# A change to a kernel

A Trainium2 kernel in raw Bass. Each change is traced through the code before it is run; then its result is given, and at the end why.

## The inputs

From the reference program:

~~~python
kernel_name = 'mk_metaformer_d4_conv_nchw256_r4_7f0809'
~~~

The reference program's inputs, by name, type and shape:

~~~text
x: float32 [8, 64, 32, 32]
L0_conv_w_qkv: float32 [768, 64]
L0_conv_w_out: float32 [64, 256]
L0_conv_b_out: float32 [64]
L0_ffn_Wg: float32 [64, 8]
L0_ffn_bg: float32 [8]
L0_ffn_W1: float32 [8, 64, 256]
L0_ffn_b1: float32 [8, 256]
L0_ffn_W2: float32 [8, 256, 64]
L0_ffn_b2: float32 [8, 64]
L1_conv_W: float32 [64, 64]
L1_conv_b: float32 [64]
L1_ffn_gate_w: float32 [64, 8]
L1_ffn_gate_b: float32 [8]
L1_ffn_W1: float32 [8, 64, 128]
L1_ffn_b1: float32 [8, 128]
L1_ffn_W2: float32 [8, 128, 64]
L1_ffn_b2: float32 [8, 64]
L2_conv_ln_w: float32 [64]
L2_conv_ln_b: float32 [64]
L2_conv_skip_scale: float32 [1]
L2_conv_proj_w: float32 [64, 64]
L2_conv_proj_b: float32 [64]
L2_conv_W_in: float32 [8, 66]
L2_conv_conv_w: float32 [48, 1, 3]
L2_conv_conv_b: float32 [48]
L2_conv_dt_bias: float32 [2]
L2_conv_A_log: float32 [2]
L2_conv_D: float32 [2]
L2_conv_rms_w: float32 [16]
L2_conv_W_out: float32 [16, 8]
L2_ffn_Wg: float32 [64, 8]
L2_ffn_bg: float32 [8]
L2_ffn_W1: float32 [8, 64, 256]
L2_ffn_b1: float32 [8, 256]
L2_ffn_W2: float32 [8, 256, 64]
L2_ffn_b2: float32 [8, 64]
L3_conv_w_reduce: float32 [64, 64]
L3_conv_w_span: float32 [9, 64]
L3_conv_gamma: float32 [64]
L3_conv_beta: float32 [64]
L3_ffn_Wr: float32 [64, 8]
L3_ffn_br: float32 [8]
L3_ffn_ln_g: float32 [8, 64]
L3_ffn_ln_b: float32 [8, 64]
L3_ffn_W1: float32 [8, 64, 256]
L3_ffn_b1: float32 [8, 256]
L3_ffn_W2: float32 [8, 256, 64]
L3_ffn_b2: float32 [8, 64]
~~~

## The kernel

This version passes the check below. Parts that the changes do not touch are left out, as marked.

~~~python
from contextlib import ExitStack
import numpy as np
import concourse.bass as bass
from concourse import mybir
FP32 = mybir.dt.float32
I32 = mybir.dt.int32
BF16 = mybir.dt.bfloat16
ALU = mybir.AluOpType
ACT = mybir.ActivationFunctionType
AX = mybir.AxisListType
B, C, S = 8, 64, 1024
R = 2
P = R * C
Q = B // R
T = 512
NT = Q * S // T
E = 8
# ... lines 18 to 21 left out
SPLIT, DM, DIN, DST, NH, HD = 8, 8, 16, 16, 2, 8
CHUNK = 32
NCH = S // CHUNK
SQ4 = P // CHUNK
UNITS4 = 2 * NH
PARTS = 3
# ... lines 28 to 31 left out
TAPS = 3
# ... lines 33 to 37 left out
LN_EPS = 1e-5
ARENA_N = 23600
CREDIT = 4
HIDDEN = {"L0": 2, "L1": 1, "L2": 2, "L3": 2}
def columns():
    sizes = [("ident", P), ("center", P), ("mean64", P), ("ones64", P), ("m_avg", C),
             ("pairs", P), ("heads", P), ("rank", E), ("eps5", 1), ("eps6", 1), ("eps10", 1), ("eps11", 1),
             ("l0_wkT", 256), ("l0_wvT", 256), ("l0_wq", 128), ("l0_woT", 128), ("l0_bo", 1),
             ("l1_wT", C), ("l1_b", C)]
    for name, blocks in HIDDEN.items():
# ... lines 48 to 54 stand in the diff
    at, out = 0, {}
    for name, n in sizes:
        out[name] = (at, n)
# ... lines 58 to 60 left out
class Count:
    def __init__(self, sem):
        self.sem, self.base = sem, 0
    def at(self, n):
        return n + self.base
class Chain:
    def __init__(self, eng, count, start=0):
        self.eng, self.count, self.start, self.n = eng, count, start, 0
# ... lines 69 to 72 left out
def build(nc, x_dram, w_dram, seg_dram, out_dram):
    ctx = ExitStack()
    with ctx:
# ... lines 76 to 78 left out
        def count(name):
            counts.append(Count(ctx.enter_context(nc.semaphore(name))))
            return counts[-1]
# ... lines 82 to 84 left out
        ARENA = sb("ARENA", [P, ARENA_N])
# ... lines 86 to 88 left out
        acc_dram = nc.dram_tensor("scratch_acc", (PARTS, P, S), BF16, kind="Internal").ap()
        eac_dram = nc.dram_tensor("scratch_eac", (P, S), FP32, kind="Internal").ap()
        end_dram = nc.dram_tensor("scratch_end", (P, NCH), FP32, kind="Internal").ap()
        gate_dram = nc.dram_tensor("scratch_g", (len(HIDDEN), NT, R, E, T), FP32, kind="Internal").ap()
        PS = ctx.enter_context(nc.psum_tensor("PS", [P, 8, T], FP32))
        def w(name, lo=0, hi=None, rows=slice(None)):
            at, n = COLS[name]
            return W[rows, at + lo:at + (n if hi is None else hi)]
# ... lines 97 to 105 left out
            def take(self, *shape):
                n = int(np.prod(shape))
                ap = self.room[:, self.used:self.used + n]
                self.used += n
                assert self.used <= self.room.shape[1], self.used
                if len(shape) == 2:
                    ap = ap.rearrange("p (a b) -> p a b", b=shape[1])
                if len(shape) == 3:
                    ap = ap.rearrange("p (a b c) -> p a b c", b=shape[1], c=shape[2])
                return ap
        ROUTED = slice(ARENA_N - Q * S, ARENA_N)
        loaded = count("loaded")
        loaded_rest = count("loaded_rest")
        FIRST = COLS["L0_wg"][0]
# ... lines 120 to 125 stand in the diff
        ln_inverted = count("ln_inverted")
        ln_normed = count("ln_normed")
# ... lines 128 to 178 left out
        c_exp = count("c_exp")
        c_gram = count("c_gram")
        c_lateral = count("c_lateral")
# ... lines 182 to 185 left out
        c_in_x = [count(f"c_in_x{k}") for k in range(2)]
        c_kept = count("c_kept")
        c_kept_b = count("c_kept_b")
        c_kept_c = count("c_kept_c")
# ... lines 190 to 196 stand in the diff
        o_gain = count("o_gain")
        c_mixed = count("c_mixed")
# ... lines 199 to 203 left out
        c_summed = count("c_summed")
        c_xd = count("c_xd")
        c_xs = count("c_xs")
# ... lines 207 to 214 left out
        m_acc = count("m_acc")
        m_bent = count("m_bent")
        m_kept = count("m_kept")
# ... lines 218 to 247 left out
        with nc.Block() as block:
            @block.sync
            def _(sp):
                xv = x_dram.rearrange("(q r) c s -> (r c) q s", r=R)
                for r in range(R):
                    src = x_dram.rearrange("(q r) c s -> r c q s", r=R)[r]
                    sp.dma_start(X[half(r), :].rearrange("c (q s) -> c q s", q=Q), src).then_inc(loaded.sem, 16)
                sp.dma_start(W[:, 0:FIRST], w_dram[:, 0:FIRST]).then_inc(loaded.sem, 16)
                sp.dma_start(W[:, FIRST:], w_dram[:, FIRST:]).then_inc(loaded_rest.sem, 16)
                sp.wait_ge(loaded.sem, CREDIT + 48)
            @block.gpsimd
            def _(pool):
                for c in counts:
                    pool.sem_inc(c.sem, CREDIT)
        for c in counts:
            c.base = CREDIT
        loaded.base += 48
        def tile(buf, t):
# ... lines 266 to 320 stand in the diff
            SQ, LOG, INV, LOG2, INV2 = (a.take(FLY, T) for _ in range(5))
            assert a.used <= ROUTED.start
            with nc.Block() as block:
                @block.tensor
                def _(pe):
                    with pe.Fori(0, NT // FLY) as i:
                        for k in range(FLY):
                            pe.wait_ge(ln_twice.sem, ln_twice.at(i * FLY + (k + 1 - FLY)))
                            nc.tensor.matmul(PS[:, k, :], w("center"), tile(src, i * FLY + k),
                                             start=True, stop=True).then_inc(ln_centered.sem, 1)
                        for k in range(FLY):
                            pe.wait_ge(ln_squared.sem, ln_squared.at(i * FLY + (k + 1)))
                            nc.tensor.matmul(PS[:, FLY + k, :], w("mean64"), SQ[:, k, :],
                                             start=True, stop=True).then_inc(ln_varied.sem, 1)
                @block.scalar
                def _(act):
                    act.preload_act_table_set(LN_EXP)
                    with act.Fori(0, NT // FLY) as i:
                        for k in range(FLY):
                            act.wait_ge(ln_centered.sem, ln_centered.at(i * FLY + (k + 1)))
                            nc.scalar.activation(SQ[:, k, :], PS[:, k, :], ACT.Square)\
                                .then_inc(ln_squared.sem, 1)
                        for k in range(FLY):
# ... lines 344 to 346 left out
                            nc.scalar.activation(LOG2[:, k, :], PS[:, FLY + k, :], ACT.Ln, bias=w("eps10"),
                                                 scale=1.0 + LN_EPS).then_inc(ln_log.sem, 1)
# ... lines 349 to 354 left out
                def _(dve):
                    with dve.Fori(0, NT // FLY) as i:
                        for k in range(FLY):
                            t = i * FLY + k
                            dve.wait_ge(ln_inverted.sem, ln_inverted.at(t * 2 + 2))
                            nc.vector.tensor_tensor(tile(once, t), PS[:, k, :], INV[:, k, :], ALU.mult)\
                                .then_inc(ln_normed.sem, 1)
                            nc.vector.tensor_tensor(tile(twice, t), PS[:, k, :], INV2[:, k, :], ALU.mult)\
                                .then_inc(ln_twice.sem, 1)
# ... lines 364 to 367 left out
        def experts(layer, over_all=False, norms=1, router=None):
            blocks = HIDDEN[layer]
            NB = E * blocks
            NORMS = norms
            renorm = norms == 2
            G = T // TOK
            GR = G * R
            a = Arena()
            XS, H = a.take(2, T), a.take(4, R * T)
# ... lines 377 to 379 left out
            WB, TMP, SUM = a.take(2, E, T), a.take(2, T), a.take(2, T)
            RT = a.take(2, T)
            gates = gate_dram[sorted(HIDDEN).index(layer)]
            SQ, CEN, VAR, INV, NEWT = (a.take(T) if norms else None for _ in range(5))
            L, M, SC, S1, S2, GATE = (a.take(GR, E) for _ in range(6))
            EX, EY = a.take(GR, E + 1), a.take(GR, E + 1)
# ... lines 386 to 444 left out
                def _(pool):
                    def tile_of(t, k):
                        for e in range(1, E):
                            pool.wait_ge(e_scaled.sem, e_scaled.at(t * E + (e + 1)))
                            if e > 1:
                                pool.wait_ge(e_added.sem, e_added.at(t * (E - 1) + (e - 1)))
                            nc.gpsimd.tensor_tensor(SUM[:, k, :], SUM[:, k, :], TMP[:, e % 2, :], ALU.add)\
                                .then_inc(e_added.sem, 1)
                    with pool.Fori(0, NT // 2) as i:
                        for k in range(2):
                            tile_of(i * 2 + k, k)
# ... lines 456 to 458 left out
                    def center(p, k, n):
                        if n:
                            pe.wait_ge(g_taken.sem, g_taken.at(p + 1))
                        else:
                            pe.wait_ge(g_rows.sem, g_rows.at(p))
                        mm(PS[:, SIDE, :], w("center"), XS[:, k, :] if n else tile(X, p),
                           start=True, stop=True).then_inc(ln_centered.sem, 1)
                    def vary(p, k, n):
                        pe.wait_ge(ln_squared.sem, ln_squared.at(p * NORMS + (n + 1)))
                        mm(PS[:, SIDE, :], w("mean64"), SQ, start=True, stop=True).then_inc(ln_varied.sem, 1)
# ... lines 469 to 545 left out
                    def square(p, n):
                        act.wait_ge(ln_taken.sem, ln_taken.at(p * (2 * NORMS) + (2 * n + 1)))
                        f(SQ, CEN, ACT.Square).then_inc(ln_squared.sem, 1)
# ... lines 549 to 722 left out
        def linear_attention():
            a = Arena()
            XIN, PC, PT, XT = a.take(2, S), a.take(2, S), a.take(R, JS, 2 * P), a.take(JS, R, C)
            NM, SUM, GT, CT = a.take(2 * R), a.take(2 * R), a.take(2 * P), a.take(2 * R, P)
# ... lines 727 to 732 left out
                def _(sp):
                    for k in range(2):
                        sp.dma_start(XIN[:, k, :], XN[:, k * S:(k + 1) * S]).then_inc(a_input[k].sem, 16)
                    with sp.Fori(0, Q // 2 - 1) as i:
                        for k in range(2):
                            sp.wait_ge(a_out.sem, a_out.at((i * 2 + k + 1) * 2))
                            sp.dma_start(XIN[:, k, :], XN[:, bass.ds(i * (2 * S) + (k + 2) * S, S)])\
                                .then_inc(a_input[k].sem, 16)
                    sp.wait_ge(loaded_rest.sem, loaded_rest.at(16))
# ... lines 742 to 882 left out
        def similarity():
            a = Arena()
            XS, XH = a.take(2, S), a.take(2, S)
            SQ, RN = a.take(S), a.take(S)
            TT = [a.take(R, JS, C) for _ in range(2)]
            RL, R2 = a.take(R, S), a.take(R, S)
            NB = JS * R
# ... lines 890 to 905 left out
                def _(sp):
                    for k in range(2):
                        sp.dma_start(XS[:, k, :], XN[:, k * S:(k + 1) * S]).then_inc(s_input[k].sem, 16)
                    with sp.Fori(0, Q // 2 - 1) as i:
                        for k in range(2):
                            sp.wait_ge(s_unit.sem, s_unit.at(i * 2 + (k + 1)))
                            sp.dma_start(XS[:, k, :], XN[:, bass.ds(i * (2 * S) + (k + 2) * S, S)])\
                                .then_inc(s_input[k].sem, 16)
# ... lines 914 to 1010 left out
        XBC = [ARENA[:, at:at + 5 * S].rearrange("p (k s) -> p k s", k=5)
               for at in (SCAN_AT + 5 * S, SCAN_AT)]
        ENDS = ARENA[:, ARENA_N - B * NH * NCH:].rearrange("p (b h j) -> p b h j", b=B, h=NH)
# ... lines 1014 to 1017 left out
        QUADS = [slice(g * CHUNK, (g + 1) * CHUNK) for g in range(SQ4)]
# ... lines 1019 to 1026 left out
        def load_ends(sp):
            for g in range(SQ4):
                for s2 in range(2):
                    rows = end_dram[QUADS[g], :].rearrange("(b s h) j -> s b h j", b=B, h=NH)[s2]
# ... lines 1031 to 1039 left out
        def load_growth(sp, b):
            for g in range(SQ4):
                lo = g * CHUNK + b * UNITS4
                src = eac_dram[lo:lo + UNITS4, :].unsqueeze(1).to_broadcast([UNITS4, HD, S])
                sp.dma_start(XBC[b % 2][QUADS[g], 3, :], src).then_inc(c_in_e[b % 2].sem, 16)
        def load_segments(sp, b):
            k = b % 2
            acc = acc_dram.rearrange("k (g b u) s -> k b g u s", g=SQ4, b=B)
            for part in range(PARTS):
                lo = SEG_DYN + part * SQ4
                sp.dma_start(MOVE[lo:lo + SQ4, :, k * S:(k + 1) * S], acc[part, b]).then_inc(c_in_s[k].sem, 16)
                for j in range(SQ4):
                    lo = SEG_AT + (part * SQ4 + j) * UNITS4
                    src = acc[part, b].rearrange("g u (n j t) -> j u n g t", j=SQ4, t=CHUNK)[j]
# ... lines 1054 to 1062 left out
        def mamba_project():
            a = Arena()
            OUT, WC = a.take(4, S), a.take(3 * TAPS, P)
            ABS, EXPA, LN1, POS, A = a.take(S), a.take(S), a.take(S), a.take(S), a.take(1)
            DT, ACC_DT, RESET, TAIL, EAC = a.take(S), a.take(S), a.take(S), a.take(S), a.take(S)
            REST, ENDS = a.take(S), a.take(NCH)
            PART = a.take(PARTS, S // 2).rearrange("p k s -> p (k s)").bitcast(BF16)\
                .rearrange("p (k s) -> p k s", k=PARTS)
            DTT, DDT = ROWS[:, 0:S], ROWS[:, S:2 * S]
            assert a.used <= SCAN_AT + 5 * S
            def chunks(v):
                return v.rearrange("p (j t) -> p j t", t=CHUNK)
            KINDS = (1, 2, 0, 3)
            NK, NU = len(KINDS), len(KINDS) * R
            with nc.Block() as block:
# ... lines 1078 to 1090 stand in the diff
                                n = u * R + r
# ... lines 1092 to 1097 stand in the diff
                            load_growth(sp, 0)
                        if q == 2:
                            for k in range(4):
                                sp.wait_ge(m_stored[k].sem, m_stored[k].at(NU // 4 * 16))
                            load_xbc(sp, 0)
                            load_z(sp, 0)
                    for k in range(4):
                        sp.wait_ge(m_stored[k].sem, m_stored[k].at(Q * NU // 4 * 16))
                @block.gpsimd
                def _(pool):
                    nc.gpsimd.memset(RESET, 1.0).then_inc(m_reset.sem, 1)
                    pool.wait_ge(m_reset.sem, m_reset.at(1))
                    nc.gpsimd.memset(chunks(RESET)[:, :, 0:1], 0.0).then_inc(m_reset.sem, 1)
                @block.tensor
                def _(pe):
                    mm = nc.tensor.matmul
# ... lines 1114 to 1137 left out
                def _(act):
# ... lines 1139 to 1152 left out
                    with act.Fori(0, Q) as q:
                        for u, k in enumerate(KINDS):
                            for r in range(R):
# ... lines 1156 to 1160 left out
                                f(OUT[:, n % 4, :], PS[:, at:at + 2, :].rearrange("p a b -> p (a b)"), ACT.Silu,
                                  bias=w("m_cb", k - 1, k) if k else 0.0).then_inc(m_silu.sem, 1)
                @block.vector
                def _(dve):
# ... lines 1165 to 1172 left out
                    step(v.tensor_scalar(POS, PS[:, 4:6, :].rearrange("p a b -> p (a b)"), w("m_dtb"), 0.0,
                                         ALU.add, ALU.max))
# ... lines 1175 to 1194 left out
                    dve.sem_inc(m_acc.sem, 1)
# ... lines 1196 to 1201 left out
        def fold_gain(dve):
            v, width = nc.vector, HIDDEN["L3"] * 128
            dve.wait_ge(f_shift.sem, f_shift.at(1))
            v.tensor_tensor(w("L3_b1"), w("L3_b1"), PS[:, 0, 0:E * HIDDEN["L3"]], ALU.add).then_inc(f_done.sem, 1)
# ... lines 1206 to 1208 left out
        def mamba_scan():
            a = Arena()
            NB = S // P
# ... lines 1212 to 1218 stand in the diff
            DECAY = a.take(2, NB * DIN, SQ4 + 1)
            GAIN, STATE = a.take(2, DIN * (SQ4 + 1)), a.take(2, DIN * (SQ4 + 1))
# ... lines 1221 to 1225 left out
            SEG, GRAM, MIX, OWN, PAST = 0, 1, 3, 5, 6
            def pieces(v):
                return v.rearrange("p (j u q) -> p j u q", u=UNITS4, q=HD)
            def cells(v):
                return v.rearrange("p (c j) -> p c j", j=SQ4 + 1)
            def whole(t):
                b, n = divmod(t, NB)
                return b, b % 2, slice(n * P, (n + 1) * P)
            with nc.Block() as block:
                @block.sync
                def _(sp):
                    load_scan(sp, 1)
                    for b in range(B):
                        if b + 2 < B:
                            sp.wait_ge(c_seg.sem, c_seg.at((b + 1) * NB))
# ... lines 1241 to 1247 stand in the diff
                        sp.dma_start(yt_dram[b], OUT[:, b % 2, :]).then_inc(c_stored[b % 2].sem, 16)
                        if b + 2 < B:
# ... lines 1250 to 1254 left out
                def _(pool):
                    def early(t):
                        b, k, now = whole(t)
# ... lines 1258 to 1263 left out
                        nc.gpsimd.tensor_copy(BS[:, t % 2, :], XBC[k][:, 1, now]).then_inc(c_kept_b.sem, 1)
# ... lines 1265 to 1268 left out
                        nc.gpsimd.tensor_tensor(pieces(XS[:, t % 2, :]), pieces(XT[:, n, :]),
                                                DDT[:, n * SQ4:(n + 1) * SQ4, b, :].unsqueeze(3)
                                                .to_broadcast([P, SQ4, UNITS4, HD]), ALU.mult).then_inc(c_xs.sem, 1)
                    def weigh(t):
                        b, k, now = whole(t)
                        n = t % NB
                        pool.wait_ge(c_mixed.sem, c_mixed.at(t + 1))
                        places = XD[:, t % 2].rearrange("p j (u c) -> p j u c", c=CHUNK + HD)
                        nc.gpsimd.tensor_tensor(places[:, :, :, 0:HD], pieces(XT[:, n, :]),
                                                DTT[:, n * SQ4:(n + 1) * SQ4, b, :].unsqueeze(3)
                                                .to_broadcast([P, SQ4, UNITS4, HD]), ALU.mult).then_inc(c_xd.sem, 1)
                    def keep_c(t):
                        b, k, now = whole(t)
# ... lines 1282 to 1288 stand in the diff
                        pool.wait_ge(c_past_mm.sem, c_past_mm.at(t + 1))
                        nc.gpsimd.tensor_tensor(SX[:, t % 2, :, :].rearrange("p j (s c) -> p s c j", s=2),
                                                cells(STATE[:, t % 2, :])[:, :, 0:SQ4].unsqueeze(1)
                                                .to_broadcast([P, 2, DIN, SQ4]),
                                                w("m_own").unsqueeze(2).unsqueeze(3).to_broadcast([P, 2, DIN, SQ4]),
                                                ALU.mult).then_inc(c_carryx.sem, 1)
                    def spread(b):
                        if b > 1:
                            pool.wait_ge(c_carried.sem, c_carried.at((b - 1) * NB))
                        for h in range(NH):
                            out = DECAY[:, b % 2, :].rearrange("p (n h q) j -> p h n q j", h=NH, q=HD)[:, h]
                            nc.gpsimd.tensor_copy(out[:, :, :, 1:],
                                                  ENDS[:, b, h, :].rearrange("p (n j) -> p n j", j=SQ4).unsqueeze(2)
                                                  .to_broadcast([P, NB, HD, SQ4])).then_inc(c_decay.sem, 1)
                    def gate(t):
                        b, k, now = whole(t)
                        if t % NB == 0:
                            pool.wait_ge(c_in_z[k].sem, c_in_z[k].at((b // 2 + 1) * 16))
# ... lines 1307 to 1316 stand in the diff
                        if t:
                            mask(t - 1)
                        if t + 1 < STEPS:
# ... lines 1320 to 1333 left out
                def _(act):
                    f = nc.scalar.activation
                    act.preload_act_table_set(LN_EXP)
                    def expand(t):
                        b, k, now = whole(t)
# ... lines 1339 to 1345 left out
                    def bend(t):
                        act.wait_ge(c_seg.sem, c_seg.at(t + 1))
                        if t > 1:
                            act.wait_ge(c_kept.sem, c_kept.at(t - 1))
                        f(L[:, t % 2, :], PS[:, SEG, :], ACT.Exp).then_inc(c_exp.sem, 1)
                    def take(t):
                        act.wait_ge(c_states.sem, c_states.at(t + 1))
                        if t > 1:
                            act.wait_ge(c_carried.sem, c_carried.at(t - 1))
# ... lines 1355 to 1376 stand in the diff
                    def turn(t):
                        b, k, now = whole(t)
                        if t % NB == 0:
                            dve.wait_ge(c_in_b[k].sem, c_in_b[k].at((b // 2 + 1) * 16))
                            dve.wait_ge(c_in_x[k].sem, c_in_x[k].at((b // 2 + 1) * 16))
# ... lines 1382 to 1386 left out
                        v.transpose(ARENA[:, at:at + 2 * gap].rearrange("p (k s) -> p k s", k=2)[:, :, 0:P],
                                    XBC[k][:, 1::-1, now]).then_inc(c_turned.sem, 1)
                    def carry(t):
                        b, n = divmod(t, NB)
                        state = PS[:, OWN, 0:P].rearrange("p (j s c) -> p s c j", s=2, c=DIN)
                        gain = cells(GAIN[:, t % 2, :])
# ... lines 1393 to 1399 left out
                        v.scalar_tensor_tensor(gain[:, :, 1:], state[:, 1], w("m_own", 1, 2), gain[:, :, 1:],
                                               ALU.mult, ALU.add).then_inc(c_taken.sem, 1)
# ... lines 1402 to 1406 left out
                        dve.wait_ge(c_taken.sem, c_taken.at(t + 1))
                        v.tensor_tensor_scan(STATE[:, t % 2, :],
                                             DECAY[:, b % 2, n * DIN:(n + 1) * DIN, :].rearrange("p c j -> p (c j)"),
                                             GAIN[:, t % 2, :], 0.0, ALU.mult, ALU.add).then_inc(c_carried.sem, 1)
                    def keep(t):
                        k = t % 2
                        dve.wait_ge(c_exp.sem, c_exp.at(t + 1))
                        dve.wait_ge(c_gram.sem, c_gram.at(t + 1))
                        dve.wait_ge(c_mixed.sem, c_mixed.at(t + 1))
                        v.tensor_tensor(M[:, k, :].rearrange("p (s h t) -> p s h t", s=2, h=NH),
                                        L[:, k, :].rearrange("p (s h t) -> p s h t", s=2, h=NH),
                                        PS[:, GRAM + k, 0:2 * P].rearrange("p (s t) -> p s t", s=2)
                                        .unsqueeze(2).to_broadcast([P, 2, NH, P]), ALU.mult).then_inc(c_kept.sem, 1)
                    def total(t):
                        b, k, now = whole(t)
                        if t % NB == 0:
                            dve.wait_ge(c_in_e[k].sem, c_in_e[k].at((b // 2 + 1) * (SQ4 * 16)))
                            if b > 1:
                                dve.wait_ge(c_stored[k].sem, c_stored[k].at(b // 2 * 16))
                        dve.wait_ge(c_past_mm.sem, c_past_mm.at(t + 3))
# ... lines 1427 to 1437 stand in the diff
                        if t + 1 < STEPS:
                            turn(t + 1)
                        carry(t)
                        keep(t)
                    for t in range(STEPS - 3, STEPS):
# ... lines 1443 to 1445 left out
                def _(pe):
                    mm = nc.tensor.matmul
# ... lines 1448 to 1451 left out
                    def gram(k):
                        for t in SLOTS:
                            for g in QUADS:
                                last = mm(PS[g, GRAM + k, 0:2 * P].rearrange("p (s t) -> p s t", s=2)[:, :, t],
                                          BS[g, k, t], CE[g, k, :, t], start=True, stop=True)
                        last.then_inc(c_gram.sem, 1)
                    def states(k):
                        for t in SLOTS:
                            for g in QUADS:
                                last = mm(PS[g, OWN, t], BT[g, 1 - k, t], XS[g, k, t], start=True, stop=True)
                        last.then_inc(c_states.sem, 1)
                    def past(k):
                        for j, t in enumerate(SLOTS):
                            for g in QUADS:
# ... lines 1466 to 1491 stand in the diff
                                past(k)
                                mix(k)
                    pe.wait_ge(c_kept.sem, c_kept.at(STEPS))
                    pe.wait_ge(c_kept_c.sem, c_kept_c.at(STEPS))
                    pe.wait_ge(c_summed.sem, c_summed.at(STEPS - 2))
# ... lines 1497 to 1500 left out
        def mamba_gate():
            a = Arena()
            G, SQ = a.take(2, R, S), a.take(2, R, S)
# ... lines 1504 to 1507 left out
            with nc.Block() as block:
                @block.sync
                def _(sp):
                    for q in range(Q):
                        if q > 1:
                            sp.wait_ge(o_squared.sem, o_squared.at((q - 1) * R))
                            sp.wait_ge(o_out.sem, o_out.at(q - 1))
                        for r in range(R):
                            sp.dma_start(G[:, q % 2, r, :], yt_dram[q * R + r]).then_inc(o_input[q % 2].sem, 16)
                @block.tensor
                def _(pe):
                    mm = nc.tensor.matmul
# ... lines 1520 to 1545 left out
                def _(act):
                    f = nc.scalar.activation
                    act.preload_act_table_set(LN_EXP)
                    def square(q):
                        k = q % 2
                        act.wait_ge(o_input[k].sem, o_input[k].at((q // 2 + 1) * (R * 16)))
                        if q > 1:
                            act.wait_ge(o_mean.sem, o_mean.at(q - 1))
                        for r in range(R):
                            f(SQ[:, k, r, :], G[:, k, r, :], ACT.Square).then_inc(o_squared.sem, 1)
# ... lines 1556 to 1581 left out
        def mamba_output():
            FLY = 4
            with nc.Block() as block:
                @block.tensor
                def _(pe):
                    with pe.Fori(0, NT // FLY) as i:
                        for k in range(FLY):
                            t = i * FLY + k
                            pe.wait_ge(p_done.sem, p_done.at(t + 1 - FLY))
                            nc.tensor.matmul(PS[:, k, :], w("m_proj"), tile(XN, t), start=True, stop=True)\
                                .then_inc(p_out.sem, 1)
                @block.vector
                def _(dve):
                    with dve.Fori(0, NT // FLY) as i:
                        for k in range(FLY):
                            t = i * FLY + k
                            dve.wait_ge(p_out.sem, p_out.at(t + 1))
                            nc.vector.scalar_tensor_tensor(tile(X, t), PS[:, k, :], w("m_projb"), tile(X, t),
                                                           ALU.add, ALU.add).then_inc(p_done.sem, 1)
        def involution():
            a = Arena()
            RR, RN = a.take(Q * S), a.take(Q * S)
            XP = a.take(2, PAD * PAD).rearrange("p k (a b) -> p k a b", b=PAD)
            TMP, SUM, OSUM, OTMP = a.take(5, T), a.take(2, T), a.take(T), a.take(T)
            TOTAL, NEGM, SS, SD, SCALE, SHIFT, VAR = (a.take(1) for _ in range(7))
# ... lines 1607 to 1609 left out
                def _(pe):
                    mm = nc.tensor.matmul
                    for t in range(NT):
                        last = mm(PS[:, t, :], w("i_wr"), XN[:, t * T:(t + 1) * T], start=True, stop=True)
                    last.then_inc(b_reduced.sem, 1)
                    for src, done in ((TOTAL, 1), (SS, 2)):
                        pe.wait_ge(b_total.sem, b_total.at(done))
                        mm(PS[:, 0, 0:1], w("pairs"), src, start=True, stop=True).then_inc(b_moment.sem, 1)
# ... lines 1618 to 1645 left out
                def _(pool):
                    nc.gpsimd.memset(XP, 0.0).then_inc(b_cleared.sem, 1)
            OWN = (2, 4, 7)
# ... lines 1649 to 1663 left out
                def _(pe):
                    with pe.Fori(0, Q) as q:
                        for h in range(2):
                            for tap in range(WIN3):
                                n = h * WIN3 + tap
                                pe.wait_ge(i_scaled.sem, i_scaled.at(q * (2 * WIN3) + (n - 3)))
                                nc.tensor.matmul(PS[:, n % 6, :], w("i_ws", tap * P, (tap + 1) * P),
                                                 RN[:, bass.ds(q * S + h * T, T)], start=True, stop=True)\
                                    .then_inc(i_kern.sem, 1)
# ... lines 1673 to 1736 left out
        with nc.Block() as block:
            @block.sync
            def _(sp):
                for r in range(R):
                    dst = out_dram.rearrange("(q r) c s -> r c q s", r=R)[r]
                    sp.dma_start(dst, X[half(r), :].rearrange("c (q s) -> c q s", q=Q))\
                        .then_inc(loaded.sem, 16)
                sp.wait_ge(loaded.sem, loaded.at(32))
def packed(inputs):
# ... lines 1746 to 1748 left out
    def put(name, a, rows=slice(None)):
        at, n = COLS[name]
        W[rows, at:at + n] = a.reshape(a.shape[0], n)
# ... lines 1752 to 1793 left out
    win = _np.stack([diagonal(m["W_in"][:, k * DIN:(k + 1) * DIN], SPLIT) for k in range(4)], 1)
    put("m_win", both(win))
    cw = _np.tile(m["conv_w"].reshape(3, 1, DIN, TAPS).transpose(0, 3, 1, 2), (1, 1, SPLIT, 1))
    put("m_cw", _np.tile(cw.reshape(1, -1), (P, 1)))
    put("m_cb", _np.tile(m["conv_b"].reshape(3, DIN).T, (SPLIT, 1)))
    wdt = _np.zeros((R, SPLIT, DM, Q, SPLIT // 2, B, 2, NH), _np.float32)
    for q in range(Q):
        for r in range(R):
            for s in range(SPLIT):
                wdt[r, s, :, q, s // 2, q * R + r, s % 2] = m["W_in"][:, 4 * DIN:]
# ... lines 1804 to 1810 stand in the diff
    put("m_skip", _np.tile(m["skip_scale"][:, None], (P, 1)))
    put("m_proj", diagonal(m["proj_w"], R))
    put("m_projb", both(m["proj_b"][:, None]))
    put("i_wr", diagonal(f["L3_conv_w_reduce"].T, R))
    put("i_ws", _np.stack([diagonal(_np.repeat(f["L3_conv_w_span"][k][:, None], C, 1), R)
# ... lines 1816 to 1829 left out
    for part in range(PARTS):
# ... lines 1831 to 1853 left out
~~~

## The check

Each version is built for the chip and then run in the instruction-level simulator with its race detector on. The run must end, and the outputs must be finite and agree with the reference within bounds. A version can fail by a data race, a semaphore race, a deadlock, NaN or inf, wrong values, a read of memory that it has not written, or a refusal by the build. The simulator fills memory that was never written with NaN and refuses most reads of bytes that still belong to an earlier tile.

## Change 1, to the kernel above

~~~diff
--- before.py
+++ after.py
@@ -48,7 +48,7 @@
         sizes += [(name + "_wg", R * E), (name + "_bg", E), (name + "_w1", E * blocks * 128),
                   (name + "_w2", E * blocks * C), (name + "_b1", E * blocks), (name + "_b2", E)]
     sizes += [("m_lnw", 1), ("m_lnb", 1), ("m_win", 4 * P), ("m_cw", TAPS * 3 * P),
-              ("m_cb", 3), ("m_wdt", Q * P), ("m_dtb", 1), ("m_alog", 1), ("m_skipx", CHUNK), ("m_own", 2),
+              ("m_cb", 3), ("m_wdt", Q * P), ("m_dtb", 1), ("m_alog", 1), ("m_skipd", 1), ("m_own", 2),
               ("m_rms", 1), ("m_wout", C), ("m_skip", 1), ("m_proj", P), ("m_projb", 1),
               ("i_wr", P), ("i_ws", WIN3 * P), ("i_gamma", 1), ("i_beta", 1),
               ("l3_g", E), ("l3_b", E)]
@@ -120,6 +120,9 @@
         stored = count("stored")
         ln_centered = count("ln_centered")
         ln_squared = count("ln_squared")
+        ln_even = count("ln_even")
+        ln_odd = count("ln_odd")
+        ln_copied = count("ln_copied")
         ln_varied = count("ln_varied")
         ln_log = count("ln_log")
         ln_scaled = count("ln_scaled")
@@ -190,7 +193,7 @@
         c_zero = count("c_zero")
         c_taken = count("c_taken")
         c_half = count("c_half")
-        c_xf = count("c_xf")
+        c_skipped = count("c_skipped")
         c_gated = count("c_gated")
         c_turned = count("c_turned")
         c_in_z = [count(f"c_in_z{k}") for k in range(2)]
@@ -266,55 +269,95 @@
             return buf[:, bass.ds(t * T, T)]
         def layer_norm(dst, src, eps, affine=None, gain=1.0):
             a = Arena()
-            FLY = 4
-            SQ, LOG, INV, NRM = (a.take(FLY, T) for _ in range(4))
+            CB, VB = 5, 3
+            LEAD = 2
+            SB = 4
+            SQ, LOG, INV, NRM = a.take(SB, T), a.take(VB, T), a.take(VB, T), a.take(VB, T)
+            COPY = a.take(NT // 2, T)
+            def skewed(lead, first, second):
+                for t in range(NT + lead):
+                    if t < NT:
+                        first(t)
+                    if t >= lead:
+                        second(t - lead)
             with nc.Block() as block:
                 @block.tensor
                 def _(pe):
-                    with pe.Fori(0, NT // FLY) as i:
-                        for k in range(FLY):
-                            pe.wait_ge(ln_normed.sem, ln_normed.at(i * FLY + (k + 1 - FLY)))
-                            nc.tensor.matmul(PS[:, k, :], w("center"), tile(src, i * FLY + k),
-                                             start=True, stop=True).then_inc(ln_centered.sem, 1)
-                        for k in range(FLY):
-                            pe.wait_ge(ln_squared.sem, ln_squared.at(i * FLY + (k + 1)))
-                            nc.tensor.matmul(PS[:, FLY + k, :], w("mean64"), SQ[:, k, :],
-                                             start=True, stop=True).then_inc(ln_varied.sem, 1)
+                    def center(t):
+                        if t >= CB:
+                            pe.wait_ge(ln_scaled.sem, ln_scaled.at(t - CB + 1))
+                        nc.tensor.matmul(PS[:, t % CB, :], w("center"), tile(src, t),
+                                         start=True, stop=True).then_inc(ln_centered.sem, 1)
+                    def vary(t):
+                        done = ln_odd if t % 2 else ln_even
+                        pe.wait_ge(done.sem, done.at(t // 2 + 1))
+                        if t >= VB:
+                            pe.wait_ge(ln_log.sem, ln_log.at(t - VB + 1))
+                        nc.tensor.matmul(PS[:, CB + t % VB, :], w("mean64"), SQ[:, t % SB, :],
+                                         start=True, stop=True).then_inc(ln_varied.sem, 1)
+                    skewed(LEAD, center, vary)
                 @block.scalar
                 def _(act):
                     act.preload_act_table_set(LN_EXP)
-                    with act.Fori(0, NT // FLY) as i:
-                        for k in range(FLY):
-                            act.wait_ge(ln_centered.sem, ln_centered.at(i * FLY + (k + 1)))
-                            nc.scalar.activation(SQ[:, k, :], PS[:, k, :], ACT.Square)\
-                                .then_inc(ln_squared.sem, 1)
-                        for k in range(FLY):
-                            act.wait_ge(ln_varied.sem, ln_varied.at(i * FLY + (k + 1)))
-                            nc.scalar.activation(LOG[:, k, :], PS[:, FLY + k, :], ACT.Ln, bias=w(eps), scale=gain)\
-                                .then_inc(ln_log.sem, 1)
-                        for k in range(FLY):
-                            act.wait_ge(ln_log.sem, ln_log.at(i * FLY + (k + 1)))
-                            nc.scalar.activation(INV[:, k, :], LOG[:, k, :], ACT.Exp, scale=-0.5)\
-                                .then_inc(ln_inverted.sem, 1)
+                    def square(t):
+                        if t % 2 == 0:
+                            act.wait_ge(ln_centered.sem, ln_centered.at(t + 1))
+                            if t >= SB:
+                                act.wait_ge(ln_varied.sem, ln_varied.at(t - SB + 1))
+                            nc.scalar.activation(SQ[:, t % SB, :], PS[:, t % CB, :], ACT.Square)\
+                                .then_inc(ln_even.sem, 1)
+                    def log(t):
+                        act.wait_ge(ln_varied.sem, ln_varied.at(t + 1))
+                        if t >= VB:
+                            act.wait_ge(ln_inverted.sem, ln_inverted.at(t - VB + 1))
+                        nc.scalar.activation(LOG[:, t % VB, :], PS[:, CB + t % VB, :], ACT.Ln, bias=w(eps), scale=gain)\
+                            .then_inc(ln_log.sem, 1)
+                    def exp(t):
+                        act.wait_ge(ln_log.sem, ln_log.at(t + 1))
+                        if t >= VB:
+                            act.wait_ge(ln_scaled.sem, ln_scaled.at(t - VB + 1))
+                        nc.scalar.activation(INV[:, t % VB, :], LOG[:, t % VB, :], ACT.Exp, scale=-0.5)\
+                            .then_inc(ln_inverted.sem, 1)
+                    def invert(t):
+                        log(t)
+                        exp(t)
+                    skewed(LEAD, square, invert)
                 @block.vector
                 def _(dve):
-                    with dve.Fori(0, NT // FLY) as i:
-                        for k in range(FLY):
-                            dve.wait_ge(ln_inverted.sem, ln_inverted.at(i * FLY + (k + 1)))
-                            if affine is None:
-                                nc.vector.tensor_tensor(tile(dst, i * FLY + k), PS[:, k, :], INV[:, k, :],
-                                                        ALU.mult).then_inc(ln_normed.sem, 1)
-                            else:
-                                nc.vector.tensor_tensor(NRM[:, k, :], PS[:, k, :], INV[:, k, :],
-                                                        ALU.mult).then_inc(ln_scaled.sem, 1)
-                                dve.wait_ge(ln_scaled.sem, ln_scaled.at(i * FLY + (k + 1)))
-                                nc.vector.tensor_scalar(tile(dst, i * FLY + k), NRM[:, k, :], w(affine[0]),
-                                                        w(affine[1]), ALU.mult, ALU.add)\
-                                    .then_inc(ln_normed.sem, 1)
-            for c in (ln_centered, ln_squared, ln_varied, ln_log, ln_inverted, ln_normed):
+                    def square(t):
+                        if t % 2:
+                            dve.wait_ge(ln_centered.sem, ln_centered.at(t + 1))
+                            nc.vector.tensor_copy(COPY[:, t // 2, :], PS[:, t % CB, :]).then_inc(ln_copied.sem, 1)
+                            if t >= SB:
+                                dve.wait_ge(ln_varied.sem, ln_varied.at(t - SB + 1))
+                            dve.wait_ge(ln_copied.sem, ln_copied.at(t // 2 + 1))
+                            nc.vector.tensor_tensor(SQ[:, t % SB, :], PS[:, t % CB, :], COPY[:, t // 2, :], ALU.mult)\
+                                .then_inc(ln_odd.sem, 1)
+                    def scale(t):
+                        dve.wait_ge(ln_inverted.sem, ln_inverted.at(t + 1))
+                        if affine is None:
+                            nc.vector.tensor_tensor(tile(dst, t), PS[:, t % CB, :], INV[:, t % VB, :],
+                                                    ALU.mult).then_inc(ln_scaled.sem, 1)
+                        else:
+                            if t >= VB:
+                                dve.wait_ge(ln_normed.sem, ln_normed.at(t - VB + 1))
+                            nc.vector.scalar_tensor_tensor(NRM[:, t % VB, :], PS[:, t % CB, :], w(affine[0]),
+                                                           INV[:, t % VB, :], ALU.mult, ALU.mult)\
+                                .then_inc(ln_scaled.sem, 1)
+                    skewed(LEAD, square, scale)
+                if affine:
+                    @block.gpsimd
+                    def _(pool):
+                        for t in range(NT):
+                            pool.wait_ge(ln_scaled.sem, ln_scaled.at(t + 1))
+                            nc.gpsimd.tensor_scalar(tile(dst, t), NRM[:, t % VB, :], w(affine[1]), None,
+                                                    ALU.add).then_inc(ln_normed.sem, 1)
+            for c in (ln_centered, ln_varied, ln_log, ln_inverted, ln_scaled):
                 c.base += NT
+            for c in (ln_even, ln_odd, ln_copied):
+                c.base += NT // 2
             if affine:
-                ln_scaled.base += NT
+                ln_normed.base += NT
         def layer_norm_twice(once, twice, src):
             a = Arena()
             FLY = 4
@@ -1078,13 +1121,6 @@
                 @block.sync
                 def _(sp):
                     load_constants(sp)
-                    sp.wait_ge(m_acc.sem, m_acc.at(9))
-                    for part in range(PARTS):
-                        sp.dma_start(acc_dram[part], PART[:, part, :]).then_inc(m_kept.sem, 16)
-                    sp.wait_ge(m_bent.sem, m_bent.at(2))
-                    sp.dma_start(eac_dram, EAC).then_inc(m_kept.sem, 16)
-                    sp.wait_ge(m_acc.sem, m_acc.at(14))
-                    sp.dma_start(end_dram, ENDS).then_inc(m_kept.sem, 16)
                     for q in range(Q):
                         for u, k in enumerate(KINDS):
                             for r in range(R):
@@ -1092,6 +1128,12 @@
                                 sp.wait_ge(m_silu.sem, m_silu.at(q * NU + (n + 1)))
                                 sp.dma_start(scratch[k][q * R + r], OUT[:, n % 4, :]).then_inc(m_stored[n % 4].sem, 16)
                         if q == 0:
+                            sp.wait_ge(m_acc.sem, m_acc.at(14))
+                            for part in range(PARTS):
+                                sp.dma_start(acc_dram[part], PART[:, part, :]).then_inc(m_kept.sem, 16)
+                            sp.dma_start(eac_dram, EAC).then_inc(m_kept.sem, 16)
+                            sp.dma_start(end_dram, ENDS).then_inc(m_kept.sem, 16)
+                        if q == 1:
                             sp.wait_ge(m_kept.sem, m_kept.at((PARTS + 2) * 16))
                             load_ends(sp)
                             load_segments(sp, 0)
@@ -1212,7 +1254,7 @@
             STEPS = B * NB
             OUT = a.take(2, S)
             L, M = a.take(2, T), a.take(2, T)
-            BS, CS, XS, XF = (a.take(2, P) for _ in range(4))
+            BS, CS, XS, YD = (a.take(2, P) for _ in range(4))
             XD = a.take(2, SQ4, UNITS4 * (CHUNK + HD))
             CE = a.take(2, 2, P)
             SX = a.take(2, SQ4, 2 * DIN)
@@ -1241,7 +1283,7 @@
                             load_segments(sp, b + 2)
                             sp.wait_ge(c_lateral.sem, c_lateral.at((b + 1) * NB * 2))
                             sp.wait_ge(c_turned.sem, c_turned.at((b + 1) * NB))
-                            sp.wait_ge(c_xf.sem, c_xf.at((b + 1) * NB))
+                            sp.wait_ge(c_skipped.sem, c_skipped.at((b + 1) * NB))
                             sp.wait_ge(c_kept_c.sem, c_kept_c.at((b + 1) * NB))
                             load_xbc(sp, b + 2)
                         sp.wait_ge(c_gated.sem, c_gated.at((b + 1) * NB))
@@ -1282,7 +1324,6 @@
                         if t % NB == 0:
                             pool.wait_ge(c_in_c[k].sem, c_in_c[k].at((b // 2 + 1) * 16))
                         pool.wait_ge(c_past_mm.sem, c_past_mm.at(t + 1))
-                        pool.wait_ge(c_xf.sem, c_xf.at(t + 1))
                         nc.gpsimd.tensor_copy(CS[:, t % 2, :], XBC[k][:, 2, now]).then_inc(c_kept_c.sem, 1)
                     def mask(t):
                         pool.wait_ge(c_carried.sem, c_carried.at(t + 1))
@@ -1307,10 +1348,10 @@
                         pool.wait_ge(c_summed.sem, c_summed.at(t + 1))
                         nc.gpsimd.tensor_tensor(OUT[:, k, now], OUT[:, k, now], XBC[k][:, 4, now], ALU.mult)\
                             .then_inc(c_gated.sem, 1)
-                    for dst in (M, XD, SX, CS, XF, DECAY):
+                    for dst in (M, XD, SX, CS, DECAY):
                         nc.gpsimd.memset(dst, 0.0).then_inc(c_zero.sem, 1)
                     early(0)
-                    pool.wait_ge(c_zero.sem, c_zero.at(6))
+                    pool.wait_ge(c_zero.sem, c_zero.at(5))
                     pool.wait_ge(c_ends.sem, c_ends.at(SQ4 * 2 * 16))
                     spread(0)
                     for t in range(STEPS):
@@ -1355,22 +1396,13 @@
                         state = PS[:, OWN, 0:P].rearrange("p (j s c) -> p s c j", s=2, c=DIN)
                         f(cells(GAIN[:, t % 2, :])[:, :, 1:], state[:, 0], ACT.Copy, scale=w("m_own", 0, 1))\
                             .then_inc(c_half.sem, 1)
-                    def keep_x(t):
-                        b, k, now = whole(t)
-                        if t % NB == 0:
-                            act.wait_ge(c_in_x[k].sem, c_in_x[k].at((b // 2 + 1) * 16))
-                        act.wait_ge(c_mixed.sem, c_mixed.at(t + 1))
-                        f(XF[:, t % 2, :], XBC[k][:, 0, now], ACT.Copy).then_inc(c_xf.sem, 1)
                     expand(0)
-                    act.wait_ge(c_zero.sem, c_zero.at(6))
+                    act.wait_ge(c_zero.sem, c_zero.at(5))
                     for t in range(STEPS):
                         if t + 1 < STEPS:
                             expand(t + 1)
                         bend(t)
                         take(t)
-                        if t:
-                            keep_x(t - 1)
-                    keep_x(STEPS - 1)
                 @block.vector
                 def _(dve):
                     v = nc.vector
@@ -1427,11 +1459,16 @@
                         v.tensor_tensor(OUT[:, k, now], PS[:, PAST + t % 2, 0:P], XBC[k][:, 3, now],
                                         ALU.mult).then_inc(c_past.sem, 1)
                         dve.wait_ge(c_mixed.sem, c_mixed.at(t + 3))
+                        if t > 1:
+                            dve.wait_ge(c_summed.sem, c_summed.at(t - 1))
+                        v.scalar_tensor_tensor(YD[:, t % 2, :], XBC[k][:, 0, now], w("m_skipd"),
+                                               PS[:, MIX + t % 2, 0:P], ALU.mult, ALU.add).then_inc(c_skipped.sem, 1)
                         dve.wait_ge(c_past.sem, c_past.at(t + 1))
-                        v.tensor_tensor(OUT[:, k, now], PS[:, MIX + t % 2, 0:P], OUT[:, k, now],
+                        dve.wait_ge(c_skipped.sem, c_skipped.at(t + 1))
+                        v.tensor_tensor(OUT[:, k, now], YD[:, t % 2, :], OUT[:, k, now],
                                         ALU.add).then_inc(c_summed.sem, 1)
                     turn(0)
-                    dve.wait_ge(c_zero.sem, c_zero.at(6))
+                    dve.wait_ge(c_zero.sem, c_zero.at(5))
                     for t in range(STEPS):
                         if t > 2:
                             total(t - 3)
@@ -1466,26 +1503,21 @@
                                 last = mm(PS[g, PAST + k, t], SX[g, k, j, :], CS[g, k, t], start=True, stop=True)
                         last.then_inc(c_past_mm.sem, 1)
                     def mix(k):
-                        for g in QUADS:
-                            mm(PS[g, MIX + k, 0:P], w("m_skipx", rows=g), XF[g, k, :], start=True, stop=False)
                         for j, t in enumerate(SLOTS):
                             for u in range(UNITS4):
                                 for g in QUADS:
                                     last = mm(PS[g, MIX + k, t], XD[g, k, j, u * CHUNK:(u + 1) * CHUNK],
                                               M[g, k, u * P + j * CHUNK:u * P + (j + 1) * CHUNK],
-                                              start=False, stop=j == SQ4 - 1 and u == UNITS4 - 1)
+                                              start=u == 0, stop=u == UNITS4 - 1)
                         last.then_inc(c_mixed.sem, 1)
-                    pe.wait_ge(c_zero.sem, c_zero.at(6))
+                    pe.wait_ge(c_zero.sem, c_zero.at(5))
                     pe.wait_ge(c_const.sem, c_const.at(6 * 16))
                     with pe.Fori(0, B // 2) as pair:
                         with pe.Fori(0, NB) as i:
                             for k in range(2):
                                 t = pair * (2 * NB) + i * 2 + k
-                                pe.wait_ge(c_exp.sem, c_exp.at(t))
-                                pe.wait_ge(c_xs.sem, c_xs.at(t + 1))
-                                pe.wait_ge(c_kept.sem, c_kept.at(t - 1))
+                                pe.wait_ge(c_taken.sem, c_taken.at(t))
                                 pe.wait_ge(c_kept_c.sem, c_kept_c.at(t - 1))
-                                pe.wait_ge(c_taken.sem, c_taken.at(t))
                                 segment(i * (2 * P) + k * P)
                                 gram(k)
                                 states(k)
@@ -1804,7 +1836,7 @@
     put("m_wdt", wdt.reshape(P, Q * P))
     put("m_dtb", _np.tile(m["dt_bias"][:, None], (P // NH, 1)))
     put("m_alog", _np.tile(m["A_log"][:, None], (P // NH, 1)))
-    put("m_skipx", _np.tile(_np.diag(_np.tile(_np.repeat(m["D"], HD), 2)), (SQ4, 1)))
+    put("m_skipd", _np.tile(_np.repeat(m["D"], HD), 2 * SQ4)[:, None])
     put("m_own", (p[:, None] // DST % 2 == _np.arange(2)).astype(_np.float32))
     put("m_rms", _np.tile(m["rms_w"][:, None], (SPLIT, 1)))
     put("m_wout", diagonal(m["W_out"], SPLIT))
~~~

### Trace

1. The diff in order.
- Columns: `m_skipx` (CHUNK wide) becomes `m_skipd` (1 wide).
- New counts `ln_even`, `ln_odd`, `ln_copied`; `c_xf` becomes `c_skipped`.
- `layer_norm` is unrolled: 5 centre banks, 3 variance banks, SQ with 4 slots, odd squares on VectorE through COPY, affine shift on GpSimd.
- `mamba_project`: stores of PART, EAC and ENDS move to q == 0 behind `m_acc.at(14)`; the `m_bent` wait goes; reloads move to q == 1.
- `mamba_scan`: XF becomes YD; the memsets drop from 6 to 5; `keep_x` goes; `total` gains a skip instruction.
- `mix`: the skip matmul goes; `start=u == 0`.
- PE scan loop: waits on `c_exp`, `c_xs` and `c_kept` go; `c_taken` and `c_kept_c` stay.
- `packed` writes `m_skipd`.

2. layer_norm banks. Centre t uses bank t % 5, variance t uses 5 + t % 3, so banks 0-4 and 5-7. `center(5)` reuses bank 0 after `ln_scaled.at(1)`. That scale(0) needs INV(0), from varied(0), from the even square by ScalarE, so both readers of bank 0 are done. For odd t, scale(t) needs varied(t), hence `ln_odd`. At the end, `center(15)` waits for `ln_scaled.at(11)`, whose producer chain needs vary(10), issued earlier (trip 12). No cycle appears.

3. layer_norm slots. `square(4)` waits for `ln_varied.at(1)`, so SQ slot 0 has been read; slots by parity never mix ScalarE and VectorE. LOG and INV slot 0 at t=3 wait for inverted(0) and scaled(0). NRM slot 0 at t=3 waits for `ln_normed.at(1)`. COPY has 8 slots, each written once. The odd square takes PS and COPY, one PSUM input, and the copy is closed by `ln_copied`. GpSimd reads NRM and `w(affine[1])`, both in SBUF. Bases: 16 each for the five, 8 for the halves, and `ln_normed` only when affine. All match the increments.

4. mamba_project stores. EAC was guarded by `m_bent.at(2)`; now `m_acc.at(14)` stands in its place. Whether the VectorE chain up to 14 waits for that bend lies in left-out lines 1175 to 1194. Not decided.

5. mix flags. The Trainium skill's PSUM page says that `first_mm` clears bits for the whole bank in the quadrants written. Is a sibling group open then? For quadrant g, slot j runs u = 0..3 before slot j+1 starts, so each accumulation is finished when the next clears bits. Finished data stays. Columns t of SLOTS j cover 0..127. Sound.

6. The skip in `total`. `XBC[k][:, 0, now]` is SBUF, MIX is the one PSUM input. The old diagonal was repeat(D, 8) tiled 2, over 4 row groups; the new column is tiled 2*4 = 8, giving 128 rows with the same value per row. `c_skipped` orders YD before the add, and the reload for b+2 waits for `c_skipped.at((b+1)*NB)`. YD slot reuse waits for `c_summed.at(t - 1)`. The input was awaited by `turn` on the same engine. Closed.

7. PE waits at a middle trip, t = 10. `c_taken.at(10)` means carry(9). VectorE order in trip 9 is total(6), turn(10), carry(9), and keep(8) was in trip 8. So BT for 10, M for the mix of step 8, and the MIX/PAST banks read by total(6) are all covered. Is SEG free? carry(9) follows `state[:, 0]` taken by ScalarE for step 9, which follows bend(9) in the ScalarE trip. That covers SEG, and the earlier expand(10) too. XS and BS for step 10 come from GpSimd `early(10)`; only `c_kept_c.at(9)`, meaning keep_c(8), could cover it, by GpSimd program order. The placement of keep_c is in left-out lines 1320 to 1333, so a middle trip may be covered.

8. PE waits at the first trip, pair = 0, i = 0, k = 0, t = 0. `c_taken.at(0)` is the base 4, already given by CREDIT. `c_kept_c.at(-1)` is 3, also already met. Before the loop stand `c_zero.at(5)` and `c_const.at(6 * 16)`. So nothing in the trip holds PE back; the old `c_xs.at(1)` was the only nontrivial wait there, since `c_exp.at(0)` and `c_kept.at(-1)` also passed at once.

9. Does the prologue cover the operands of trip 0? GpSimd issues five memsets (M, XD, SX, CS, DECAY), each incrementing `c_zero`, and only then `early(0)`. `early(0)` writes `BS[:, 0, :]` with `c_kept_b`, and `XS[:, 0, :]` with `c_xs`. `c_zero.at(5)` is met by the memsets, which precede both writes. BS and XS are not in the memset tuple. `c_const` counts constants by DMA and increments nothing after early(0).

10. Could a helper wait instead? `gram(k)` goes straight to `mm(... BS[g, k, t], CE[g, k, :, t] ...)`, and `states(k)` straight to `mm(PS[g, OWN, t], BT[g, 1 - k, t], XS[g, k, t] ...)`. Neither has a wait. The body of `segment` is in left-out lines 1448 to 1451, but it is given only a column offset, while a wait on `c_xs` needs a step count. On the printed lines, PE at t=0 reads BS and XS while GpSimd may be about to write them. BT for step 0 comes from `turn(0)` on VectorE, with `c_taken.at(0)` implying nothing about it; the same gap.

11. How this shows. PE and GpSimd are independent streams, and the Trainium skill's overview says that they synchronise only through semaphores. The GpSimd copy into BS comes right behind the fifth memset, and XS needs VectorE's transpose first, so PE can reach `gram(0)` and `states(0)` before those writes land. ARENA bytes are shared with earlier layers, so stale finite data is likelier than unwritten memory there. The unordered write and read is what the race detector should report, before output values are compared.

12. Trip 1 for comparison: `c_taken.at(1)` needs carry(0), after turn(1), so BT is closed; `c_kept_c.at(0)` is the base, so XS for step 1 has no count either. carry(0) depends on states(0) alone and says nothing about GpSimd's early(1). The gap is thus met at t = 0 and again at t = 1.

13. Weighing. The layer norm, the new skip and the matmul flags hold. EAC is undecided on left-out lines. The removed `c_xs` wait leaves XS and BS without an order against PE at the first two steps, on every schedule. The forecast is a data race in `mamba_scan`, with the left-out `segment` body as the only doubt.

Verdict before the run: it fails with a data race (chance of passing: 14 in 100).

### Result

The version failed with a data race.

~~~text
RaceCondition: Single-core race (core 0)
READ(ARENA) without proper synchronization with prior op WRITE(ARENA) which is Activation instruction #447, but this READ is only synchronized with Activation instructions through #446.
Prior Instruction I-6999 : ACT Activation wait:S[c_in_c0]>=20 out=[dt.float32@ARENA_set+6400:[[23600, 128], [1, 128]]] in=[dt.float32@ARENA_set+20016:[[23600, 128], [1, 128]], 0, dt.float32@W_set+14861:[[16356, 128], [1, 1]], 0] func=ActivationFunctionType.Copy  update:S[c_lateral]++1
Current Instruction I-9119 :  PE Matmult out=[dt.float32@PS_set+512:[[4096, 32], [128, 2], [1, 32]]] in=[dt.float32@ARENA_set+6400:[[23600, 32], [128, 2], [1, 32]], dt.float32@ARENA_set+4096:[[23600, 32], [1, 32]]] start_tensor_calc=True stop_tensor_calc=True tile_size=(32, 32) tile_position=(0, 0) 
~~~

## Trying a fix

Step 8 found it: nothing holds PE back at trip 0. #9119 is `gram(0)`; 6400 is CE slot 0, written by #6999 in ScalarE's `expand(0)`, beside BS at 4096. The removed `c_xs.at(t + 1)` can return; it likely carried `c_lateral` through GpSimd, in left-out lines of `early`.

~~~diff
--- before.py
+++ after.py
@@ -1517,4 +1517,5 @@
                             for k in range(2):
                                 t = pair * (2 * NB) + i * 2 + k
+                                pe.wait_ge(c_xs.sem, c_xs.at(t + 1))
                                 pe.wait_ge(c_taken.sem, c_taken.at(t))
                                 pe.wait_ge(c_kept_c.sem, c_kept_c.at(t - 1))
~~~

At t = 0 the passing kernel had no other non-trivial trip wait, so `c_xs.at(1)` should order CE as well as BS, XS and BT. Later, `c_taken.at(t)` follows keep(t-2) and ScalarE's take(t-1), which stand for `c_kept` and `c_exp`. `early(t)` follows mask(t-2), so SX is covered too. The wait was there before, so a deadlock is unlikely. The remaining risks are a wait inside left-out lines and a fault hidden in the new skip path. Chance of passing: 85 in 100.

The patched version passed the check.

The run confirms that `c_xs.at(t + 1)` closes the race; it was not run on a chip. It cures the fault with a real order, but brings back one of three dropped waits on every trip and gives up that part of the change; whether the later trips need it is not shown. The place of `early` behind `mask`, and `carry` waiting for `take`, were guesses at left-out lines. The EAC store behind `m_acc.at(14)` passed too.

## Why change 1 failed

The deciding rule, from the Trainium skill's overview page, is that engines run in parallel and synchronise only through semaphores. Before the change, PE's wait for GpSimd's `early` protected these reads at the first trip. That it also ordered ScalarE's `expand(0)` must come through left-out lines, since no printed line ties `c_xs` to ScalarE; the passing run supports it. A chip could therefore read stale CE, BS or XS (not run).

The trace in hindsight. Step 8 decided it, with step 9: nothing holds PE back in trip 0 once `c_xs` is gone. Steps 9 and 10 tested BS, XS and BT but never who orders CE, though step 10 quoted it.

Step 12 is false in "carry(0) depends on states(0) alone": it also adds into the half of GAIN that ScalarE writes, in a `take(0)` that follows `expand(1)`, so CE for step 1 is covered. Its point about GpSimd stands, and the restored wait asks for `c_xs.at(2)` there.

Step 4 rested on left-out lines; the patched version keeps the same EAC store behind `m_acc.at(14)`, so the check accepts it. Steps 7 and 10 leaned on the unseen place of `keep_c` and body of `segment`. The race at `gram(0)`, which follows `segment`, agrees with step 10. The run agrees with step 7 that `c_taken.at(t)` can stand for `c_exp` and `c_kept`, but with `c_xs` back on every trip it does not test whether `c_kept_c` covers XS and BS.

Steps 2 and 3 took the wrong tile count: `Q` is 4, so `NT` is 4 * 1024 / 512 = 8, not 16. There is no `center(15)`; the last is `center(7)`, which waits for `ln_scaled.at(3)` and so needs `vary(2)`, issued in trip 4. COPY has 4 slots, and the bases grow by 8 and 4, not 16 and 8. The conclusions of both steps still hold.

To carry over. When a per-trip wait is dropped because a later-stage counter implies it, evaluate the remaining waits at the first trips, where credits or negative indices already meet them, and check every operand of each instruction, including those ordered only through another engine.
